# A change to a kernel

A Trainium2 kernel in raw Bass. Each change is traced through the code before it is run; then its result is given, and at the end why.

## The inputs

From the reference program:

~~~python
kernel_name = 'mk_metaformer_d2_conv_nchw512_r4_37a0b8'
~~~

The reference program's inputs, by name, type and shape:

~~~text
x: float32 [16, 128, 32, 32]
L0_conv_conv_w: float32 [128, 8, 3, 3]
L0_conv_bn1_gamma: float32 [128]
L0_conv_bn1_beta: float32 [128]
L0_conv_bn2_gamma: float32 [128]
L0_conv_bn2_beta: float32 [128]
L0_conv_prelu_a: float32 [128]
L0_ffn_W_router: float32 [128, 8]
L0_ffn_W1: float32 [8, 128, 512]
L0_ffn_b1: float32 [8, 512]
L0_ffn_W2: float32 [8, 512, 128]
L0_ffn_b2: float32 [8, 128]
L1_conv_w_v: float32 [16, 16, 8]
L1_conv_w1: float32 [8, 16, 8]
L1_conv_gn_gamma: float32 [64]
L1_conv_gn_beta: float32 [64]
L1_conv_w2: float32 [9, 8]
L1_conv_b2: float32 [9]
L1_ffn_gate_w: float32 [16, 128]
L1_ffn_gate_b: float32 [16]
L1_ffn_w1: float32 [16, 128, 64]
L1_ffn_w3: float32 [16, 128, 64]
L1_ffn_w2: float32 [16, 64, 128]
~~~

## The kernel

This version passes the check below. Parts that the changes do not touch are left out, as marked.

~~~python
from collections import namedtuple
from contextlib import ExitStack, contextmanager
import numpy as np
import concourse.bass as bass
from concourse import mybir
from concourse.alu_op_type import AluOpType as ALU
ACT = mybir.ActivationFunctionType
AX = mybir.AxisListType
F32, F16, BF16 = mybir.dt.float32, mybir.dt.float16, mybir.dt.bfloat16
I32, U32 = mybir.dt.int32, mybir.dt.uint32
IMAGES, C, SIDE = 16, 128, 32
PIX = SIDE * SIDE
TOKENS = IMAGES * PIX
HALF = 512
P = 128
TILES = TOKENS // P
FLIGHT = 4
# ... lines 18 to 21 left out
E0, H0 = 8, 512
# ... lines 23 to 28 left out
FIELD = 256
RING, OUTS, LANDINGS = 8, 8, 4
# ... lines 31 to 38 left out
BLOCK = 512
BT, BLOCKS = BLOCK // P, TOKENS // BLOCK
# ... lines 41 to 48 left out
WCOLS = 4 * H0 + C
EPS_C, EPS = 1e-6, 1e-5
REGION = TOKENS + SLOT
UNITS, UNIT_TILES = TOKENS // HALF, HALF // P
SPAN_UNITS = (2, 2, 2, 3, 3, 4, 4, 4, 4, 4)
SPANS, SPAN = len(SPAN_UNITS), max(SPAN_UNITS) * UNIT_TILES
SPAN_FIRST = [sum(SPAN_UNITS[:c]) for c in range(SPANS)]
SPAN_OF = [c for c in range(SPANS) for _ in range(SPAN_UNITS[c])]
ROW_UNITS, SENT_SETS = 12, 5
EARLY = 6
FIRST_TILES = sum(SPAN_UNITS[:EARLY + 1]) * UNIT_TILES + PAIRS
TABLES_AT, BIAS_AT, ROWS_AT = 25, 24, 27
BASE_AT = {8 + 2 * e: e for e in range(E0)}
# ... lines 62 to 64 left out
PAIR_LIST = [(a, b) for a in range(E0) for b in range(a + 1, E0)]
# ... lines 66 to 74 left out
def wait_apart(engine, sem, value, passed):
    engine.wait_ge(sem, value)
# ... lines 77 to 79 left out
def setup_constants(nc, env, a):
    with ExitStack() as ctx:
# ... lines 82 to 92 left out
        def _(dve):
# ... lines 94 to 97 left out
            dve.memset(env.eps[:, 0:1], EPS_C).then_inc(cast, 1)
            dve.memset(env.eps[:, 1:2], EPS).then_inc(cast, 1)
            dve.memset(env.eps[:, 2:3], 0.0).then_inc(cast, 1)
            dve.memset(env.ones32[:, :], 1.0).then_inc(cast, 1)
            dve.wait_ge(cast, 7)
def chain(engine, sem):
    count = [0]
    def link(instruction):
        count[0] += 1
        instruction.then_inc(sem, 1)
        engine.wait_ge(sem, count[0])
    return link
def phase_norm0(nc, env, a):
    X, Y = env.X, env.Y
    with ExitStack() as ctx:
        sem = lambda n: ctx.enter_context(nc.semaphore(n))
        loaded = [sem(f"n0_loaded{q}") for q in range(2)]
        cent_ready, sq_ready, var_ready = sem("n0_cent_ready"), sem("n0_sq_ready"), sem("n0_var_ready")
        ln_ready, rstd_ready, norm_free = sem("n0_ln_ready"), sem("n0_rstd_ready"), sem("n0_norm_free")
        zeroed, stats = sem("n0_zeroed"), sem("n0_stats")
        sq = [ctx.enter_context(nc.sbuf_tensor(f"n0_sq{k}", [P, HALF], F32)) for k in range(FLIGHT)]
        rs = [ctx.enter_context(nc.sbuf_tensor(f"n0_rs{k}", [P, HALF], F32)) for k in range(FLIGHT)]
        bank = lambda i: env.psum[i // 2][:, i % 2 * HALF:(i % 2 + 1) * HALF]
        cent, var = [bank(k) for k in range(FLIGHT)], [bank(FLIGHT + k) for k in range(FLIGHT)]
# ... lines 122 to 144 left out
        def _(pe):
# ... lines 146 to 149 left out
            def unit(i, k, last):
                pe.wait_ge(sq_ready, i * FLIGHT + k + 1)
                pe.matmul(var[k], env.avg[:, :], sq[k][:, :], start=True, stop=True).then_inc(var_ready, 1)
# ... lines 153 to 160 left out
        def _(act):
            def square(n, k):
                act.wait_ge(cent_ready, n + 1)
                act.activation(sq[k][:, :], cent[k], ACT.Square).then_inc(sq_ready, 1)
            def unit(i, k, last):
# ... lines 166 to 169 left out
                act.activation(rs[k][:, :], var[k], ACT.Ln, bias=env.eps[:, 0:1], scale=1.0).then_inc(ln_ready, 1)
                act.wait_ge(ln_ready, n + 1)
                act.activation(rs[k][:, :], rs[k][:, :], ACT.Exp, scale=-0.5).then_inc(rstd_ready, 1)
# ... lines 173 to 177 left out
        def _(dve):
            dve.sem_inc(norm_free, FLIGHT)
            def unit(i, k, last):
                n = i * FLIGHT + k
                dve.wait_ge(rstd_ready, n + 1)
# ... lines 183 to 187 left out
def phase_conv(nc, env, a):
    Y, CONV, par = env.Y, env.CONV, env.par
    with ExitStack() as ctx:
        sem = lambda n: ctx.enter_context(nc.semaphore(n))
        sb = lambda n, s, d=F32: ctx.enter_context(nc.sbuf_tensor(n, s, d))
        w_loaded, w_sign, w_spread, w_turned, w_ready = (sem(f"cv_w_{x}") for x in ("loaded", "sign", "spread", "turned", "ready"))
        var1, rs1, coef1, border = sem("cv_var1"), sem("cv_rs1"), sem("cv_coef1"), sem("cv_border")
        sign_ready, conv_ready, evac_free, stats, steps, asteps = (sem(f"cv_{x}") for x in
            ("sign_ready", "conv_ready", "evac_free", "stats", "steps", "asteps"))
        var2, rs2 = sem("cv_var2"), sem("cv_rs2")
# ... lines 198 to 214 left out
        def _(dve):
# ... lines 216 to 218 left out
            for k in range(TAPS):
                dve.tensor_tensor(
                    spread[:, k, :].rearrange("p (g i) -> p g i", i=GROUP_IN),
                    sg[:, :].rearrange("p (i k) -> p k i", k=TAPS)[:, k:k + 1, :].broadcast_to([P, C // GROUP_IN, GROUP_IN]),
                    env.mask_group[:, :].unsqueeze(2).broadcast_to([P, C // GROUP_IN, GROUP_IN]),
# ... lines 224 to 227 left out
            dve.tensor_tensor(B1, b1, tmp, ALU.subtract).then_inc(coef1, 1)
# ... lines 229 to 237 left out
            link(dve.tensor_scalar(dev[:, :], cw[:, :], wmean, None, ALU.subtract))
# ... lines 239 to 257 left out
            link(dve.tensor_tensor(B2, b2, tmp, ALU.subtract))
        @block.scalar
        def _(act):
# ... lines 261 to 266 left out
            link(act.activation(lnv1, vari1, ACT.Ln, bias=env.eps[:, 1:2], scale=1.0))
            act.activation(rstd1, lnv1, ACT.Exp, scale=-0.5).then_inc(rs1, 1)
            act.wait_ge(coef1, 1)
            act.wait_ge(border, 2)
            def sign(n, q):
                act.wait_ge(evac_free, n + 1)
                act.activation(padded[q][:, 1:1 + SIDE, 1:1 + SIDE],
                               image(Y, n).rearrange("p (h w) -> p h w", w=SIDE), ACT.Sign, bias=B1, scale=A1)\
                   .then_inc(sign_ready, 1)
            def evacuate(n, q):
                act.wait_ge(conv_ready, n + 1)
                act.activation(image(CONV, n), env.psum[2 + q][:, :], ACT.Copy).then_inc(evac_free, 1)
# ... lines 279 to 287 left out
            link(act.activation(wln, wss, ACT.Ln, scale=1.0 / (GROUP_IN * TAPS - 1)))
            act.activation(wrs, wln, ACT.Exp, scale=-0.5).then_inc(rs1, 1)
            act.wait_ge(var2, 1)
            link(act.activation(lnv2, sv, ACT.Ln, bias=env.eps[:, 1:2], scale=1.0))
            act.activation(rstd2, lnv2, ACT.Exp, scale=-0.5).then_inc(rs2, 1)
# ... lines 293 to 317 left out
def experts0(nc, env, ctx, tables, weights_ready, early_rows, all_rows, pad, turn_later, take_later):
    W, Y = env.weights, env.Y
    sem = lambda n: ctx.enter_context(nc.semaphore(n))
    taken = [0]
    def view(cols, dtype=F32):
        size = cols if dtype in (F32, U32) else cols // 2
        first, taken[0] = taken[0], taken[0] + size
        part = Y[:, first:first + size]
        return part if dtype is F32 else part.bitcast(dtype)
    landed = [sem(f"m0_landed{k}") for k in range(RING // 2)]
    rows_ready, turned, x_ready, xl_ready = sem("m0_rows_ready"), sem("m0_turned"), sem("m0_x_ready"), sem("m0_xl_ready")
    h_ready, hi_ready, h_split, y_ready = ([sem(f"m0_{n}{e}") for e in range(2)] for n in ("h_ready", "hi_ready", "h_split", "y_ready"))
    part_ready, out_ready, result_free = (sem(f"m0_{n}") for n in ("part_ready", "out_ready", "result_free"))
    stored, ready = [sem(f"m0_stored{k}") for k in range(LANDINGS)], sem("m0_ready")
# ... lines 332 to 342 left out
    at = lambda i: bass.ds(i % RING, 1)
    gate = lambda i, g: rows[:, at(i), C + g:C + g + 1].rearrange("p k c -> p (k c)")
    count = lambda engine, k, low, high: engine.value_load(env.totals[0:1, k:k + 1], min_val=low, max_val=high)
    def experts_sync(sp):
        def group(j, pads, base=0):
            def announce(k):
                sp.wait_ge(landed[k % (RING // 2)], j * 32 + (16 if k < RING // 2 else 32))
                sp.sem_inc(rows_ready, 1)
# ... lines 351 to 375 left out
        pool.indirect_dma_start(env.yt, bass.IndirectOffsetOnAxis(ap=token[:, k:k + 1], axis=0), result[:, k, :], None,
                                bounds_check=TOKENS - 1, oob_is_err=False).then_inc(stored[k % LANDINGS], 16)
# ... lines 378 to 392 left out
    def experts_tensor(pe):
        def turn_rows(i):
            pe.wait_ge(rows_ready, i + 1)
            pe.wait_ge(x_ready, i + 1)
            pe.wait_ge(xl_ready, i + 1)
            for part_ in range(2):
                mm = pe.matmul(turn[part_],
                               halves[:, at(i), part_ * C:(part_ + 1) * C].rearrange("p k c -> p (k c)"), idh[:, :], start=True, stop=True)
            mm.then_inc(turned, 1)
        def up(i, e, expert):
            w = W[:, expert * WCOLS:(expert + 1) * WCOLS]
            pe.wait_ge(x_ready, i + 2)
            for m in range(KM):
# ... lines 406 to 408 left out
                high, low = w[:, m * P:(m + 1) * P], w[:, H0 + m * P:H0 + (m + 1) * P]
                pe.matmul(out, high, xh, start=True, stop=False)
                pe.matmul(out, low, xh, start=False, stop=False)
# ... lines 412 to 416 left out
        def down(i, e, expert):
# ... lines 418 to 423 left out
            for k in range(KM):
                cols = slice(k * P, (k + 1) * P)
                high, low = w[:, 2 * H0 + k * P:2 * H0 + (k + 1) * P], w[:, 3 * H0 + k * P:3 * H0 + (k + 1) * P]
                pe.matmul(y[e], hh[e][:, cols], high, start=(k == 0), stop=False)
                pe.matmul(y[e], hh[e][:, cols], low, start=False, stop=False)
# ... lines 429 to 447 left out
        for entry in range(ENTRIES):
# ... lines 449 to 451 left out
            if entry % 2 == 0:
                word = pe.value_load(env.words[0:1, entry // 2:entry // 2 + 1], min_val=0, max_val=FIELD ** 3 - 1)
                first, final = word % FIELD, word // FIELD % FIELD
            else:
                first, final = word // FIELD % FIELD + 1, word // FIELD ** 2
            with maybe_loop(pe, first, final) as i:
                tile(i, pair, pair)
            tile(final, pair, following)
    def experts_scalar(act):
        def take(i):
            act.wait_ge(turned, i + 1)
            if not isinstance(i, int) or i > 0:
                act.wait_ge(h_ready[1], i * 2)
            act.activation(xh[0:C - 1, :], turn[0][0:C - 1, :], ACT.Copy).then_inc(x_ready, 1)
# ... lines 466 to 478 left out
        def tile(i):
# ... lines 480 to 482 left out
            act.activation(part[:, :], y[0], ACT.Copy, scale=gate(i, 0)).then_inc(part_ready, 1)
# ... lines 484 to 501 left out
    def experts_vector(dve):
        def take(i):
            dve.wait_ge(turned, i + 1)
# ... lines 505 to 507 left out
        def low(i, e, h):
            cols = part_cols[h]
            dve.wait_ge(hi_ready[e], i * 2 + h + 1)
            dve.scalar_tensor_tensor(hl[e][:, cols], hidden[e][h], 0.0, hh[e][:, cols], ALU.max, ALU.subtract).then_inc(h_split[e], 1)
        take(0)
        take_later(dve)
        for e in range(2):
            for h in range(2):
                low(0, e, h)
        take(1)
        def tile(i):
            low(i + 1, 0, 0)
            take(i + 2)
            low(i + 1, 0, 1)
            low(i + 1, 1, 0)
            low(i + 1, 1, 1)
# ... lines 524 to 536 left out
        with dve.Fori(early, total) as i:
            tile(i)
        for k in range(OUTS - 1):
            i = total + k
            dve.wait_ge(result_free, i + 1)
            dve.tensor_scalar(token[:, bass.ds(i % OUTS, 1)], env.lane, 0.0, float(TOKENS), ALU.mult, ALU.add).then_inc(out_ready, 1)
    return Programs(experts_sync, send, experts_gpsimd, experts_tensor, experts_scalar, prepare, experts_vector, result_free)
def phase_tokens0(nc, env, a):
    X, Y, CONV, par, W = env.X, env.Y, env.CONV, env.par, env.weights
    with ExitStack() as ctx:
        sem = lambda n: ctx.enter_context(nc.semaphore(n))
# ... lines 548 to 555 stand in the diff
        sent, padded = [sem(f"d0_sent{k}") for k in range(SENT_SETS)], [sem(f"d0_padded{k}") for k in range(2)]
        tables = sem("r0_tables")
        w_loaded, based, high, low = sem("w0_loaded"), sem("w0_based"), sem("w0_high"), sem("w0_low")
        wr, both = sb("t0_wr", [P, E0]), sb("t0_both", [P, C + E0])
        mix_u, mix_r = sb("t0_mix_u", [P, P]), sb("t0_mix_r", [P, P])
        edge = sb("t0_edge", [P, 2])
# ... lines 562 to 568 stand in the diff
        v = {k: sb(f"r0_{k}", [P, SPAN])[:, :] for k in
             ("top1", "top2", "rev1", "rev2", "gap", "ex", "g1", "g2", "swap", "hi", "lo", "pid", "rank")}
        spent = [k[:, :, :].rearrange("p t e -> p (t e)") for k in (l, hit, l2)]
        named = Y[:, E0 * H0 - 2 * P:E0 * H0]
        at = [0]
        def cut(n):
            at[0] += n
            return named[:, at[0] - n:at[0]]
        tiles1, cum1, first1, work = (cut(PAIRS) for _ in range(4))
        from0, later, base2, from2 = cut(PAIRS + 1), cut(LATER + 1), cut(LATER), cut(LATER + 1)
        lane2, eights, table, inside = cut(1), cut(1), cut(2), cut(1)
        cum2, first2, delta2 = spent[0][:, 0:LATER + 1], spent[1][:, 0:LATER], spent[2][:, 0:LATER]
        whole1, whole2, whole8 = work.bitcast(I32), spent[0][:, LATER + 1:LATER + 1 + PAIRS].bitcast(I32), eights.bitcast(I32)
        words2, ends = spent[1][0:1, LATER:LATER + PAIRS // 2], Y[0:1, E0 * H0 - 3 * P:E0 * H0 - 3 * P + PAIRS].bitcast(I32)
        last_row = Y[:, 0:E0 * H0]
        raw = Y[:, E0 * H0:E0 * 3 * H0].rearrange("p (e n) -> p e n", e=E0)
        rest0 = E0 * 3 * H0
        b2, rest = (Y[0:E0, rest0 + k * C:rest0 + (k + 1) * C] for k in range(2))
        parts = [Y[0:E0, rest0 + (4 + k) * C // 2:rest0 + (5 + k) * C // 2].bitcast(BF16) for k in range(3)]
        biasrow = W[:, :].rearrange("p (e n) -> p e n", n=WCOLS)[:, :, 4 * H0:4 * H0 + C].bitcast(BF16)
        halves = rows[:, :, :].rearrange("p t c -> p (t c)").bitcast(F16).rearrange("p (t c) -> p t c", t=ROW_UNITS * UNIT_TILES)
        mixture = [env.psum[0][:, k * HALF:(k + 1) * HALF] for k in range(2)]
        turned = env.psum[1:3]
        prefix, spare = env.psum[3][:, 0:(SPAN + 1) * PAIRS], env.psum[3][:, HALF:PIX]
        A2, B2, alpha = par[:, 7:8], par[:, 8:9], par[:, 4:5]
        rest_alpha, bias = edge[:, 0:1], edge[:, 1:2]
        half = lambda buf, n: buf[:, n * HALF:(n + 1) * HALF]
        place = lambda j: j // 2 * HALF + j % 2 * (C + E0)
        tiles_of = lambda n: turned[n % 2][:, :].rearrange("p (b q) -> p b q", b=2)[:, :, 0:2 * (C + E0)]\
            .rearrange("p b (s c) -> p b s c", s=2)
        by_bank = lambda ap: ap.rearrange("p (b s) c -> p b s c", b=2)
        block = ctx.enter_context(nc.Block())
        def rows_of(n):
            first = n % ROW_UNITS * UNIT_TILES
            return halves[:, first:first + UNIT_TILES, :]
        def tiles_in(c):
            return SPAN_UNITS[c] * UNIT_TILES
        def span_rows(c):
            first = SPAN_FIRST[c] % ROW_UNITS * UNIT_TILES
            return rows[:, first:first + tiles_in(c), :]
        def slots_of(c):
            return slice(SPAN_FIRST[c] * UNIT_TILES, SPAN_FIRST[c] * UNIT_TILES + tiles_in(c))
        def sent_by(c):
            return sum(tiles_in(k) for k in range(c % SENT_SETS, c + 1, SENT_SETS)) * 16
        def rows_free(engine, c):
            for n in range(SPAN_FIRST[c], SPAN_FIRST[c] + SPAN_UNITS[c]):
                if n >= ROW_UNITS and (n == SPAN_FIRST[c] or SPAN_OF[n - ROW_UNITS] != SPAN_OF[n - 1 - ROW_UNITS]):
                    earlier = SPAN_OF[n - ROW_UNITS]
                    engine.wait_ge(sent[earlier % SENT_SETS], sent_by(earlier))
        def step_at(n, long_step, short_step):
            done = [c for c in range(SPANS) if SPAN_FIRST[c] + SPAN_UNITS[c] - 1 + (long_step if SPAN_UNITS[c] == 4 else short_step) == n]
# ... lines 620 to 633 left out
        def weights_ready(pe):
            pe.wait_ge(low, 2 * E0)
            pe.wait_ge(w_loaded, 16 * (E0 + 5))
        def turn_later(pe):
            pe.wait_ge(counted, 3)
            pe.transpose(turned[1][0:1, HALF:HALF + P], table[:, 1:2], env.idf[:, :]).then_inc(counted, 1)
        def take_later(dve):
            dve.wait_ge(counted, 4)
            dve.tensor_scalar(env.row_table[:, P:2 * P], turned[1][0:1, HALF:HALF + P], float(SLOT), None, ALU.mult).then_inc(tables, 1)
        experts = experts0(nc, env, ctx, tables, weights_ready, early_rows, all_rows, pad, turn_later, take_later)
        @block.sync
        def _(sp):
            sp.dma_start(wr[:, :], a["w_router"]).then_inc(wr_loaded, 16)
            sp.dma_start(env.xg[0:SLOT, :], env.zero[:, :]).then_inc(padded[0], 16)
            sp.wait_ge(sum_ready, E0 * H0 // HALF)
            sp.dma_start(last_row, a["w1_last"]).then_inc(w_loaded, 16)
            for e in range(E0):
                sp.wait_ge(sum_ready, E0 * H0 // HALF + (e + 1) * 2 * H0 // HALF)
# ... lines 652 to 654 left out
            sp.wait_ge(w_loaded, 16 * (E0 + 1))
            sp.dma_start(b2, a["b2"].rearrange("o (e c) -> (o e) c", e=E0)).then_inc(w_loaded, 16)
            sp.wait_ge(based, E0 + 1)
            for k in range(3):
                sp.wait_ge(w_loaded, 16 * (E0 + 2 + k))
# ... lines 660 to 662 left out
        def _(pe):
            pe.wait_ge(wr_loaded, 16)
            pe.matmul(spare[:, 0:E0], env.cen[:, :], wr[:, :], start=True, stop=True).then_inc(wr_turned, 1)
# ... lines 666 to 674 left out
            def turn(n):
                pe.wait_ge(x_ready, n + 1)
                if n >= 2:
                    pe.wait_ge(taken, n - 1)
                for j in range(UNIT_TILES):
                    at = n * HALF + j * P
                    mm = pe.matmul(turned[n % 2][:, place(j):place(j) + C + E0], X[:, at:at + P], both[:, :], start=True, stop=True)
                mm.then_inc(rows_ready, 1)
            def ranks(c, part):
                m = tiles_in(c)
                if part == 0:
                    pe.wait_ge(summed, c + 1)
                    pe.matmul(prefix[:, 0:(m + 1) * PAIRS], env.idf[:, :], seen[:, :].unsqueeze(1).broadcast_to([P, m + 1, PAIRS]),
# ... lines 688 to 690 left out
                for t in range(0, 6) if part == 0 else range(6, m):
                    mm = pe.matmul(prefix[:, (t + 1) * PAIRS:(m + 1) * PAIRS], env.ones16[:, :],
                                   hot[:, t:t + 1, :].broadcast_to([P, m - t, PAIRS]), start=False, stop=(t == m - 1))
# ... lines 694 to 712 left out
        def _(act):
            act.preload_act_table_set("natural_log_exp_and_others")
            act.wait_ge(coef, 1)
            def positive(n):
                act.wait_ge(sum_ready, n + 1)
                if n >= 2:
                    act.wait_ge(mixed, n - 1)
                act.activation(r[n % 2][:, :], u[n % 2][:, :], ACT.Relu, bias=B2, scale=1.0).then_inc(relu_ready, 1)
            def keep(n):
                act.wait_ge(mixed, n + 1)
                act.activation(half(X, n), mixture[n % 2], ACT.Identity, bias=bias, scale=1.0).then_inc(x_ready, 1)
            def square(n):
                act.wait_ge(rows_ready, n + 1)
# ... lines 726 to 745 stand in the diff
                act.activation(v["ex"][:, 0:m], v["gap"][:, 0:m], ACT.Exp).then_inc(exp_ready, 1)
            def round_weights(e):
                act.wait_ge(based, e + 1)
                act.wait_ge(sum_ready, min(UNITS, -(-(e + 1) * WCOLS // HALF)))
                at = e * WCOLS
                act.activation(W[:, at:at + H0], raw[:, e, 0:H0], ACT.Copy, scale=WSCALE).then_inc(high, 1)
                act.activation(W[:, at + 2 * H0:at + 3 * H0], raw[:, e, H0:2 * H0], ACT.Copy, scale=WSCALE).then_inc(high, 1)
            positive(0)
            positive(1)
            keep(0)
            for n in range(UNITS):
# ... lines 757 to 769 left out
        @block.vector
        def _(dve):
            link = chain(dve, steps)
            dve.memset(seen[:, :], 0.0).then_inc(summed, 1)
            dve.tensor_scalar(mix_u[:, :], env.idf[:, :], alpha, None, ALU.mult).then_inc(mats_ready, 1)
            link(dve.tensor_scalar(rest_alpha, alpha, -1.0, 1.0, ALU.mult, ALU.add))
            dve.tensor_scalar(mix_r[:, :], env.idf[:, :], rest_alpha, None, ALU.mult).then_inc(mats_ready, 1)
            dve.tensor_tensor(bias, alpha, B2, ALU.mult).then_inc(coef, 1)
            def residual(n):
                if n >= 2:
                    dve.wait_ge(mixed, n - 1)
# ... lines 781 to 791 stand in the diff
            taken_for = lambda c: (SPAN_FIRST[c] + SPAN_UNITS[c])
            def views(c):
                m = tiles_in(c)
                return {k: x[:, 0:m] for k, x in v.items()}, l[:, 0:m, :], hit[:, 0:m, :], l2[:, 0:m, :], hot[:, 0:m, :], m
            def choose(c):
                w, ls, hs, l2s, _, m = views(c)
                dve.wait_ge(taken, taken_for(c))
                link(dve.tensor_reduce(w["top1"], ls, AX.X, ALU.max))
                link(dve.tensor_tensor(hs, ls, over_e(w["top1"]), ALU.is_equal))
                link(dve.tensor_tensor(hs, hs, rev(m), ALU.mult))
                link(dve.tensor_reduce(w["rev1"], hs, AX.X, ALU.max))
# ... lines 803 to 805 left out
                dve.tensor_tensor(w["gap"], w["top2"], w["top1"], ALU.subtract).then_inc(gap_ready, 1)
            def pair(c):
# ... lines 808 to 813 left out
                dve.tensor_tensor(w["hi"], w["lo"], w["hi"], ALU.subtract)
                link(dve.tensor_scalar(w["pid"], w["lo"], -1.0, float(E0), ALU.mult, ALU.add))
                link(dve.scalar_tensor_tensor(w["pid"], w["lo"], float(E0 - 1), w["pid"], ALU.add, ALU.mult))
# ... lines 817 to 819 left out
                dve.tensor_tensor(hots, w["pid"].unsqueeze(2).broadcast_to([P, m, PAIRS]),
                                  env.pair_no.unsqueeze(1).broadcast_to([P, m, PAIRS]), ALU.is_equal).then_inc(hot_ready, 1)
            def share(c):
# ... lines 823 to 830 left out
                link(dve.tensor_tensor(w["lo"], w["g1"], w["g2"], ALU.subtract))
                link(dve.tensor_tensor(w["swap"], w["swap"], w["lo"], ALU.mult))
                dve.tensor_tensor(tail(0), w["g2"], w["swap"], ALU.add)
                link(dve.tensor_tensor(tail(1), w["g1"], w["swap"], ALU.subtract))
# ... lines 835 to 845 left out
            def base(e):
                dve.wait_ge(w_loaded, 16 * (e + 2))
                dve.tensor_tensor(raw[:, e, 0:H0], raw[:, e, 0:H0], last_row[:, e * H0:(e + 1) * H0], ALU.subtract).then_inc(based, 1)
            def low_weights(e):
                at = e * WCOLS
                dve.wait_ge(high, 2 * e + 2)
                for k in range(2):
                    dve.scalar_tensor_tensor(W[:, at + (2 * k + 1) * H0:at + (2 * k + 2) * H0], raw[:, e, k * H0:(k + 1) * H0], WSCALE,
                                             W[:, at + 2 * k * H0:at + (2 * k + 1) * H0], ALU.mult, ALU.subtract).then_inc(low, 1)
            def bias_parts():
                dve.wait_ge(w_loaded, 16 * (E0 + 2))
                link(dve.tensor_scalar(b2, b2, WSCALE ** 2, None, ALU.mult))
                link(dve.tensor_copy(parts[0], b2))
                link(dve.tensor_tensor(rest, b2, parts[0], ALU.subtract))
                link(dve.tensor_copy(parts[1], rest))
                link(dve.tensor_tensor(rest, rest, parts[1], ALU.subtract))
                link(dve.tensor_copy(parts[2], rest))
            def counts_to_words(words, cums, tiles, out):
                two = lambda x: x[0:1, :].rearrange("p (a b) -> p a b", b=2)
                link(dve.scalar_tensor_tensor(words, two(cums)[:, :, 0], float(FIELD + 1), two(tiles)[:, :, 0], ALU.mult, ALU.subtract))
                link(dve.scalar_tensor_tensor(words, two(cums)[:, :, 1], float(FIELD ** 2), words, ALU.mult, ALU.add))
                link(dve.tensor_scalar(out, words, -float(FIELD ** 2 + FIELD), None, ALU.add))
            def first_tables():
# ... lines 869 to 874 left out
                link(dve.tensor_tensor_scan(cum1, tiles1, env.eps[:, 2:3].broadcast_to([P, PAIRS]), 0.0, ALU.add, ALU.add))
                dve.tensor_copy(env.totals[:, 1:2], cum1[0:1, PAIRS - 1:PAIRS])
                counts_to_words(work[0:1, 0:PAIRS // 2], cum1, tiles1, env.words[:, 0:PAIRS // 2])
                dve.tensor_tensor(first1, cum1, tiles1, ALU.subtract)
                link(dve.scalar_tensor_tensor(from0[:, 1:], seen_early[:, :], float(SLOT), env.pair_no, ALU.is_ge, ALU.mult))
                link(dve.tensor_scalar(base2[:, 0:8], from0[:, 1 + PAIRS - 8:], float(REGION // SLOT), None, ALU.mult))
                link(dve.scalar_tensor_tensor(from0[:, 1:], from0[:, 1:], float(REGION // SLOT), first1, ALU.mult, ALU.subtract))
                link(dve.tensor_tensor(work, from0[:, 1:], from0[:, 0:PAIRS], ALU.subtract))
# ... lines 883 to 894 left out
            def later_tables():
# ... lines 896 to 900 left out
                link(dve.tensor_tensor(later[:, 9:], later[:, 9:], full[:, :], ALU.subtract))
                link(dve.tensor_scalar(later[:, 9:], later[:, 9:], 1.0, None, ALU.max))
                link(dve.tensor_tensor_scan(cum2, later, env.eps[:, 2:3].broadcast_to([P, LATER + 1]), 0.0, ALU.add, ALU.add))
# ... lines 904 to 907 left out
                link(dve.tensor_tensor(first2, cum2[:, 1:], later[:, 1:], ALU.subtract))
                link(dve.tensor_tensor(from2[:, 1:], base2, first2, ALU.subtract))
                link(dve.tensor_tensor(delta2, from2[:, 1:], from2[:, 0:LATER], ALU.subtract))
# ... lines 911 to 916 left out
            dve.tensor_copy(both[:, C:C + E0], spare[:, 0:E0]).then_inc(mats_ready, 1)
# ... lines 918 to 945 left out
            choose(SPANS - 1)
            pair(SPANS - 1)
            share(SPANS - 1)
            route(SPANS - 1)
            later_tables()
            experts.vector(dve)
        @block.gpsimd
        def _(pool):
            pool.sem_inc(experts.result_free, OUTS)
            def scatter(c, t):
                at = SPAN_FIRST[c] * UNIT_TILES + t
# ... lines 957 to 963 stand in the diff
                if unit < UNITS and t % 4 == 0:
                    pool.wait_ge(sq_ready, unit * UNIT_TILES + 1)
                if unit + 1 < UNITS and t % 4 == 2:
                    pool.wait_ge(x_ready, unit + 2)
            for c in range(SPANS - 2):
                known(c)
                for t in range(tiles_in(c)):
                    keep_pace(c, t)
                    scatter(c, t)
            known(SPANS - 2)
            rest = [(c, t) for c in (SPANS - 2, SPANS - 1) for t in range(tiles_in(c))]
# ... lines 975 to 982 left out
def phase_involution(nc, env, a, out):
    X, par = env.X, env.par
    with ExitStack() as ctx:
        names = ("gathered0 gathered1 turned x_added cent_ready sq_ready var_ready ln_ready rstd_ready y_ready t_ready v_ready "
                 "padded_ready e2_ready group_ready group_taken gvar_ready gln_ready grstd_ready gain_ready coef_ready "
                 "tf_ready relu_ready split_ready tap_ready product_ready summed pool_summed pool_joined own_joined w_loaded w_ready border sent").split()
        S = {n: ctx.enter_context(nc.semaphore(f"iv_{n}")) for n in names}
        sb = lambda n, s, d=F32: ctx.enter_context(nc.sbuf_tensor(f"iv_{n}", s, d))
# ... lines 991 to 994 left out
        sq, rs, y = (sb(n, [P, PIX]) for n in ("sq", "rs", "y"))
# ... lines 996 to 1022 left out
        def _(sp):
# ... lines 1024 to 1026 left out
            def reload(n, q):
                sp.wait_ge(S["turned"], n * 2 + 2)
# ... lines 1029 to 1049 left out
        def _(pool):
# ... lines 1051 to 1058 left out
            pool.tensor_tensor(wb[0:64, :, :], w2[0:64, :, :], wa[0:64, :, :], ALU.subtract).then_inc(S["w_ready"], 1)
# ... lines 1060 to 1085 left out
        def _(pe):
            def turn(n, q, h):
# ... lines 1088 to 1095 left out
                mm.then_inc(S["turned"], 1)
# ... lines 1097 to 1101 left out
            def variance(n, h):
                pe.wait_ge(S["sq_ready"], n * 2 + h + 1)
                pe.wait_ge(S["split_ready"], n + 1)
                pe.matmul(D[0][:, halves[h]], env.avg[:, :], sq[:, halves[h]], start=True, stop=True).then_inc(S["var_ready"], 1)
# ... lines 1106 to 1132 left out
            def body(n, q, ahead):
                first = isinstance(n, int) and n == 0
                tap(n, q, 0)
                if first:
# ... lines 1137 to 1144 left out
                if not first:
# ... lines 1146 to 1149 left out
                if not first:
# ... lines 1151 to 1179 left out
        def _(act):
            act.preload_act_table_set("natural_log_exp_and_others")
            def square(n, h):
                act.wait_ge(S["cent_ready"], n * 2 + h + 1)
                act.activation(sq[:, halves[h]], cent[h], ACT.Square).then_inc(S["sq_ready"], 1)
            def rstd(n, h):
# ... lines 1186 to 1188 left out
                act.activation(part, D[0][:, halves[h]], ACT.Ln, bias=env.eps[:, 0:1], scale=1.0).then_inc(S["ln_ready"], 1)
                act.wait_ge(S["ln_ready"], j)
                act.activation(part, part, ACT.Exp, scale=-0.5).then_inc(S["rstd_ready"], 1)
            def values(n, q):
                if not isinstance(n, int) or n > 0:
                    act.wait_ge(S["product_ready"], n * TAPS - TAPS + 2)
                for h in range(2):
                    act.wait_ge(S["v_ready"], n * 2 + h + 1)
                    act.activation(xv[q][:, 1 + 16 * h:17 + 16 * h, 1:1 + SIDE], D[1][:, halves[h]].rearrange("p (h w) -> p h w", w=SIDE),
                                   ACT.Copy).then_inc(S["padded_ready"], 1)
            def moments(n):
                act.wait_ge(S["t_ready"], n + 1)
                act.activation(unread[0][:, :], D[0][:, :], ACT.Copy, scale=1.0 / PIX, accum_out=t[:, 0:1]).then_inc(S["e2_ready"], 1)
                act.activation(unread[1][:, :], D[0][:, :], ACT.Square, scale=PIX ** -0.5, accum_out=t[:, 1:2]).then_inc(S["e2_ready"], 1)
            def coefficients(n):
                act.wait_ge(S["group_ready"], n + 1)
                act.activation(t[:, 4:6], D[1][:, 0:2], ACT.Copy, scale=-1.0).then_inc(S["group_taken"], 1)
                act.wait_ge(S["group_taken"], n + 1)
                act.activation(t[:, 7:8], t[:, 4:5], ACT.Identity, bias=t[:, 5:6], scale=t[:, 4:5]).then_inc(S["gvar_ready"], 1)
                act.wait_ge(S["gvar_ready"], n + 1)
                act.activation(t[:, 8:9], t[:, 7:8], ACT.Ln, bias=env.eps[:, 1:2], scale=-1.0).then_inc(S["gln_ready"], 1)
                act.wait_ge(S["gln_ready"], n + 1)
                act.activation(t[:, 9:10], t[:, 8:9], ACT.Exp, scale=-0.5).then_inc(S["grstd_ready"], 1)
                act.wait_ge(S["grstd_ready"], n + 1)
                act.activation(t[:, 10:11], t[:, 9:10], ACT.Copy, scale=gn[:, 0:1]).then_inc(S["gain_ready"], 1)
                act.wait_ge(S["gain_ready"], n + 1)
                act.activation(t[:, 11:12], t[:, 4:5], ACT.Identity, bias=gn[:, 1:2], scale=t[:, 10:11]).then_inc(S["coef_ready"], 1)
            def relu(n, q):
                act.wait_ge(S["coef_ready"], n + 1)
                act.activation(D[0][:, :], D[0][:, :], ACT.Relu, bias=t[:, 11:12], scale=t[:, 10:11]).then_inc(S["tf_ready"], 1)
                act.wait_ge(S["tf_ready"], n + 1)
                act.activation(ct[q][:, :], D[0][:, :], ACT.Copy).then_inc(S["relu_ready"], 1)
            def norm(n):
                for h in range(2):
                    square(n, h)
                for h in range(2):
                    rstd(n, h)
# ... lines 1226 to 1243 left out
        def _(dve):
# ... lines 1245 to 1247 left out
            def add_x(n, h):
                dve.wait_ge(S["turned"], n * 2 + h + 1)
                dve.tensor_tensor(half(X, n, h), D[1][:, 0:HALF], half(X, n, h), ALU.add).then_inc(S["x_added"], 1)
            def norm(n, h):
                dve.wait_ge(S["rstd_ready"], n * 2 + h + 1)
# ... lines 1253 to 1255 left out
            def split(n, q):
                dve.wait_ge(S["relu_ready"], n + 1)
                dve.tensor_tensor(ct[q][64:128, :], D[0][64:128, :], ct[q][64:128, :], ALU.subtract).then_inc(S["split_ready"], 1)
# ... lines 1259 to 1277 left out
            def body(n, q, ahead):
                first = isinstance(n, int) and n == 0
                for k in range(TAPS):
                    product(n, q, k)
                    if first and k < 2:
# ... lines 1283 to 1303 left out
def phase_gate1(nc, env, a):
    X, XN, WT = env.X, env.XN, env.WT
    with ExitStack() as ctx:
        names = ("gate_loaded w_loaded w_ready cleared cent_ready sq_ready var_ready ln_ready rs_ready xn_ready kept logits_ready ex_ready "
                 "sel_ready rank_ready ranked wp_ready w_turned wt_ready steps ends_ready decided").split()
        S = {n: ctx.enter_context(nc.semaphore(f"g1_{n}")) for n in names}
        sb = lambda n, s, d=F32: ctx.enter_context(nc.sbuf_tensor(f"g1_{n}", s, d))
        gate_w, gate_b, before_mask = sb("gate_w", [P, E1]), sb("gate_b", [P, E1]), sb("before_mask", [P, G1, G1])
        sq, rs, xs = ([sb(f"{n}{q}", [P, BLOCK]) for q in range(2)] for n in ("sq", "rs", "xs"))
# ... lines 1313 to 1316 left out
        place, keep = sb("place", [P, BT, G1]), sb("keep", [P, BT, G1])
        sel = sb("sel", [P, BT, G1], BF16)
        total, taken, room, need = sb("total", [P, BT]), sb("taken", [P, G1]), sb("room", [P, G1]), sb("need", [P, G1])
# ... lines 1320 to 1322 left out
        cent, var, logits = ([env.psum[i][:, q * HALF:(q + 1) * HALF] for q in range(2)] for i in range(3))
        rank = env.psum[3][:, 0:BT * G1].rearrange("p (s g) -> p s g", g=G1)
        tot, turned = env.psum[3][:, BT * G1:BT * G1 + G1], env.psum[3][:, HALF:PIX]
        loads = [(gate_w[:, :], a["gate_w"]), (gate_b[:, :], a["gate_b"].broadcast_to([P, E1])),
                 (before_mask[:, :, :], a["k_before"].broadcast_to([P, G1, G1]))]
# ... lines 1328 to 1332 left out
        def blocks(engine, body, last=None):
# ... lines 1334 to 1354 left out
        def _(pe):
# ... lines 1356 to 1358 left out
            def variance(n, q):
                pe.wait_ge(S["sq_ready"], n + 1)
                pe.matmul(var[q], env.avg[:, :], sq[q][:, :], start=True, stop=True).then_inc(S["var_ready"], 1)
# ... lines 1362 to 1368 left out
            def ranks(n):
                pe.wait_ge(S["sel_ready"], n + 1)
                pe.wait_ge(S["ranked"], n + 2)
                pe.matmul(rank, env.idf[:, :], taken[:, :].unsqueeze(1).broadcast_to([P, BT, G1]), start=True, stop=False)
# ... lines 1373 to 1379 left out
            def turn_weights(n):
                pe.wait_ge(S["wp_ready"], n + 1)
                pe.wait_ge(S["wt_ready"], n + 1)
                for s in range(BT):
                    mm = pe.matmul(turned[:, s * P:(s + 1) * P], parts[:, s, :], env.idb[:, :], start=True, stop=True)
# ... lines 1385 to 1398 left out
        def _(act):
# ... lines 1400 to 1403 left out
            def norm(n, q):
                act.wait_ge(S["cent_ready"], n + 1)
                act.activation(sq[q][:, :], cent[q], ACT.Square).then_inc(S["sq_ready"], 1)
                act.wait_ge(S["var_ready"], n + 1)
                act.activation(rs[q][:, :], var[q], ACT.Ln, bias=env.eps[:, 1:2], scale=1.0).then_inc(S["ln_ready"], 1)
                act.wait_ge(S["ln_ready"], n + 1)
                act.activation(rs[q][:, :], rs[q][:, :], ACT.Exp, scale=-0.5).then_inc(S["rs_ready"], 1)
                act.wait_ge(S["xn_ready"], n + 3)
                act.activation(cols(XN, n % BLOCKS), xs[q][:, :], ACT.Copy).then_inc(S["kept"], 1)
                act.wait_ge(S["logits_ready"], n + 1)
                act.wait_ge(S["ranked"], n + 1)
                act.activation(scores[q][:, :, :, :].rearrange("p s g e -> p (s g e)"), logits[q][:, 0:BT * E1], ACT.Exp, scale=-1.0)\
                    .then_inc(S["ex_ready"], 1)
            def take_weights(n):
                act.wait_ge(S["w_turned"], n + 2)
                act.activation(cols(WT, n), turned, ACT.Copy).then_inc(S["wt_ready"], 1)
# ... lines 1420 to 1425 left out
        def _(dve):
            dve.sem_inc(S["ranked"], 2)
            dve.sem_inc(S["xn_ready"], 2)
            wide = lambda ap: ap.unsqueeze(3).broadcast_to([P, BT, G1, 2])
# ... lines 1430 to 1436 left out
            def select(n, q):
# ... lines 1438 to 1441 left out
                step(n, 2, dve.tensor_tensor(biased[:, :, :, :].rearrange("p s g e -> p s (g e)"),
                                             scores[q][:, :, :, :].rearrange("p s g e -> p s (g e)"),
                                             gate_b[:, :].unsqueeze(1).broadcast_to([P, BT, E1]), ALU.add))
                step(n, 3, dve.tensor_tensor(group[:, :, :], biased[:, :, :, 0], biased[:, :, :, 1], ALU.add))
                own = group[:, :, :].unsqueeze(3).broadcast_to([P, BT, G1, G1])
                other = group[:, :, :].unsqueeze(2).broadcast_to([P, BT, G1, G1])
# ... lines 1448 to 1450 left out
                step(n, 6, dve.tensor_tensor(flat(tie), flat(tie), mask16[:, :, :].rearrange("p g h -> p (g h)")
                                             .unsqueeze(1).broadcast_to([P, BT, G1 * G1]), ALU.mult))
                step(n, 7, dve.tensor_tensor(flat(above), flat(above), flat(tie), ALU.add))
                step(n, 8, dve.tensor_reduce(place[:, :, :], above[:, :, :, :], AX.X, ALU.add))
                dve.tensor_scalar(sel[:, :, :], place[:, :, :], float(TOP_G), None, ALU.is_lt).then_inc(S["sel_ready"], 1)
# ... lines 1456 to 1459 left out
            def weigh(n, q):
                dve.wait_ge(S["rank_ready"], n + 1)
                step(n, 12, dve.scalar_tensor_tensor(keep[:, :, :], rank, float(CAP), total[:, :].unsqueeze(2).broadcast_to([P, BT, G1]),
# ... lines 1463 to 1485 left out
            dve.memset(taken[:, :], 0.0).then_inc(S["decided"], 1)
# ... lines 1487 to 1502 left out
def phase_experts1(nc, env, a, out):
    X, XN, WT, served = env.X, env.XN, env.WT, env.served
    with ExitStack() as ctx:
        names = "up_ready sig_steps mid_ready down_ready x_done sent".split()
        S = {n: ctx.enter_context(nc.semaphore(f"e1_{n}")) for n in names}
        sb = lambda n, s, d=F32: ctx.enter_context(nc.sbuf_tensor(f"e1_{n}", s, d))
# ... lines 1509 to 1551 left out
        def _(act):
            act.preload_act_table_set("natural_log_exp_and_others")
            last = act.value_load(served[0:1, G1:G1 + 1], min_val=G1, max_val=G1 * BLOCKS)
            with act.Fori(0, last) as i:
                for q in range(2):
                    j, s = i * 6 + q * 3, sig[q]
                    act.wait_ge(S["up_ready"], j + 1)
                    act.activation(s[:, :], A[q], ACT.Exp, scale=-1.0).then_inc(S["sig_steps"], 1)
                    act.wait_ge(S["sig_steps"], j + 1)
                    act.activation(s[:, :], s[:, :], ACT.Ln, bias=env.ones32[:, 0:1], scale=1.0).then_inc(S["sig_steps"], 1)
                    act.wait_ge(S["sig_steps"], j + 2)
                    act.activation(s[:, :], s[:, :], ACT.Exp, scale=-1.0).then_inc(S["sig_steps"], 1)
# ... lines 1564 to 1597 left out
def build(nc, a, out):
    env = Env()
    with ExitStack() as ctx:
        sb = lambda n, s, d=F32: ctx.enter_context(nc.sbuf_tensor(n, s, d))
        env.X = sb("X", [P, TOKENS])
        env.cen, env.avg, env.idf = sb("cen", [P, P]), sb("avg", [P, P]), sb("idf", [P, P])
        env.ltri, env.ones16, env.idb = sb("ltri", [P, P], BF16), sb("ones16", [P, P], BF16), sb("idb", [P, P], BF16)
        env.ones32 = sb("ones32", [P, 1])
        env.small = sb("small", [P, SMALL])
        env.mask_group = env.small[:, 0:16]
        env.rev = env.small[:, 16:24]
        env.pair_no = env.small[:, 24:24 + PAIRS]
        env.lane = env.small[:, 52:53]
        env.par, env.eps = sb("par", [P, 9]), sb("eps", [P, 3])
        env.slot, env.totals = sb("slot", [P, TILES], U32), sb("totals", [1, 2], I32)
        env.row_table = sb("row_table", [1, 2 * P], I32)
        env.token_no = env.small[:, SMALL - TILES:SMALL]
        env.words = sb("words", [1, ENTRIES // 2], I32)
        env.zero = sb("zero_row", [P, ROW])
        env.passed = ctx.enter_context(nc.semaphore("passed"))
        env.bnst = sb("bnst", [P, IMAGES * 12])
        env.psum = [ctx.enter_context(nc.psum_tensor(f"ps{i}", [P, 2 * HALF], F32)) for i in range(4)]
        xg = nc.dram_tensor("dispatched", ((PAIRS + 1) * REGION, ROW), F32, kind="Internal").ap()
        yt = nc.dram_tensor("expert_out", (TOKENS, C), F32, kind="Internal").ap()
        env.xg, env.yt = xg, yt
# ... lines 1623 to 1708 left out
~~~

## The check

Each version is built for the chip and then run in the instruction-level simulator with its race detector on. The run must end, and the outputs must be finite and agree with the reference within bounds. A version can fail by a data race, a semaphore race, a deadlock, NaN or inf, wrong values, a read of memory that it has not written, or a refusal by the build. The simulator fills memory that was never written with NaN and refuses most reads of bytes that still belong to an earlier tile. The race detector takes semaphore waits and drains, with what follows from them, as order. Queue order serves between TensorE's matmuls and transposes, except in the row-tile case below; on another engine it does not order a compute instruction's write after an earlier compute instruction's read, whatever the distance. It also counts as data races, when nothing orders them, two engines on one PSUM bank and 32-partition quadrant, reads included; two matmuls from different row tiles of one tiling mode into one bank and quadrant; and two Pool instructions in which different Q7 cores both read or both write the same 16 partitions, the cores being counted from each operand's start partition. A wait on an engine's compute instruction covers its earlier compute instructions. Most reads of SBUF or PSUM bytes last written under another tensor's name are refused, padding included.

## Change 1, to the kernel above

~~~diff
--- before.py
+++ after.py
@@ -548,8 +548,8 @@
         sb = lambda n, s, d=F32: ctx.enter_context(nc.sbuf_tensor(n, s, d))
         wr_loaded, wr_turned, mats_ready, coef = sem("t0_wr_loaded"), sem("t0_wr_turned"), sem("t0_mats_ready"), sem("t0_coef")
         sum_ready, relu_ready, mixed, x_ready = sem("t0_sum_ready"), sem("t0_relu_ready"), sem("t0_mixed"), sem("t0_x_ready")
-        rows_ready, sq_ready, ln_ready, rstd_ready, scaled = (sem(f"t0_{x}") for x in
-            ("rows_ready", "sq_ready", "ln_ready", "rstd_ready", "scaled"))
+        rows_ready, sq_ready, ln_ready, rstd_ready = (sem(f"t0_{x}") for x in
+            ("rows_ready", "sq_ready", "ln_ready", "rstd_ready"))
         normed, taken, steps = sem("t0_normed"), sem("t0_taken"), sem("t0_steps")
         hot_ready, prefix_ready, gap_ready, exp_ready = (sem(f"r0_{x}") for x in ("hot_ready", "prefix_ready", "gap_ready", "exp_ready"))
         routed, summed, counted, ends_ready = sem("r0_routed"), sem("r0_summed"), sem("r0_counted"), sem("r0_ends_ready")
@@ -562,7 +562,7 @@
         u = [sb(f"t0_u{k}", [P, HALF]) for k in range(2)]
         r = [sb(f"t0_r{k}", [P, HALF]) for k in range(2)]
         rows = sb("d0_rows", [P, ROW_UNITS * UNIT_TILES, ROW])
-        sq, var, rstd = sb("t0_sq", [P, UNIT_TILES, C]), sb("t0_var", [P, UNIT_TILES]), sb("t0_rstd", [P, UNIT_TILES])
+        sq, var, rstd = sb("t0_sq", [P, UNIT_TILES, C]), sb("t0_var", [P, UNIT_TILES]), sb("t0_rstd", [P, 2, UNIT_TILES])
         l, hit, l2 = (sb(f"r0_{x}", [P, SPAN, E0]) for x in ("l", "hit", "l2"))
         hot = sb("r0_hot", [P, SPAN, PAIRS], BF16)
         seen, seen_early, full = sb("r0_seen", [P, PAIRS]), sb("r0_seen_early", [P, PAIRS]), sb("r0_full", [P, PAIRS])
@@ -726,20 +726,21 @@
                 for j in range(UNIT_TILES):
                     act.activation(sq[:, j, :], turned[n % 2][:, place(j):place(j) + C], ACT.Square, accum_out=var[:, j:j + 1]).then_inc(sq_ready, 1)
             def normalize(n):
+                scale = rstd[:, n % 2, :]
                 act.wait_ge(sq_ready, (n + 1) * UNIT_TILES)
-                act.activation(rstd[:, :], var[:, :], ACT.Ln, bias=env.eps[:, 1:2], scale=1.0 / C).then_inc(ln_ready, 1)
+                if n >= 2:
+                    act.wait_ge(taken, n - 1)
+                act.activation(scale, var[:, :], ACT.Ln, bias=env.eps[:, 1:2], scale=1.0 / C).then_inc(ln_ready, 1)
                 act.wait_ge(ln_ready, n + 1)
-                act.activation(rstd[:, :], rstd[:, :], ACT.Exp, scale=-0.5).then_inc(rstd_ready, 1)
-                act.wait_ge(rstd_ready, n + 1)
-                for j in range(UNIT_TILES):
-                    at = turned[n % 2][:, place(j):place(j) + C + E0]
-                    act.activation(at, at, ACT.Copy, scale=rstd[:, j:j + 1]).then_inc(scaled, 1)
+                act.activation(scale, scale, ACT.Exp, scale=-0.5).then_inc(rstd_ready, 1)
                 c = SPAN_OF[n]
                 if n == SPAN_FIRST[c]:
                     rows_free(act, c)
                     act.activation(span_rows(c)[:, :, C + 2], env.token_no[:, slots_of(c)], ACT.Copy)
-                act.wait_ge(scaled, (n + 1) * UNIT_TILES)
-                act.activation(by_bank(rows_of(n)[:, :, 0:C]), tiles_of(n)[:, :, :, 0:C], ACT.Copy).then_inc(normed, 1)
+                act.wait_ge(rstd_ready, n + 1)
+                for j in range(UNIT_TILES):
+                    act.activation(rows_of(n)[:, j, 0:C], turned[n % 2][:, place(j):place(j) + C], ACT.Copy, scale=scale[:, j:j + 1])\
+                       .then_inc(normed, 1)
             def shares(c):
                 act.wait_ge(gap_ready, c + 1)
                 m = tiles_in(c)
@@ -781,11 +782,15 @@
                 dve.scalar_tensor_tensor(u[n % 2][:, :], half(CONV, n), A2, half(Y, n), ALU.mult, ALU.add).then_inc(sum_ready, 1)
             def scores(n):
                 first = (n - SPAN_FIRST[SPAN_OF[n]]) * UNIT_TILES
-                dve.wait_ge(normed, n + 1)
-                dve.tensor_copy(by_bank(l[:, first:first + UNIT_TILES, :]), tiles_of(n)[:, :, :, C:C + E0])
+                scale = rstd[:, n % 2, :]
+                dve.wait_ge(normed, (n + 1) * UNIT_TILES)
+                dve.tensor_tensor(by_bank(l[:, first:first + UNIT_TILES, :]), tiles_of(n)[:, :, :, C:C + E0],
+                                  by_bank(scale.unsqueeze(2).broadcast_to([P, UNIT_TILES, E0])), ALU.mult)
                 at = rows_of(n)
-                dve.tensor_tensor(by_bank(at[:, :, C:2 * C]), tiles_of(n)[:, :, :, 0:C], by_bank(at[:, :, 0:C]), ALU.subtract)\
-                   .then_inc(taken, 1)
+                for j in range(UNIT_TILES):
+                    low = dve.scalar_tensor_tensor(at[:, j, C:2 * C], turned[n % 2][:, place(j):place(j) + C], scale[:, j:j + 1], at[:, j, 0:C],
+                                                   ALU.mult, ALU.subtract)
+                low.then_inc(taken, 1)
             over_e = lambda x: x.unsqueeze(2).broadcast_to([P, x.shape[1], E0])
             rev = lambda m: env.rev.unsqueeze(1).broadcast_to([P, m, E0])
             flat = lambda x: x.rearrange("p t e -> p (t e)")
@@ -957,7 +962,7 @@
                 pool.indirect_dma_start(env.xg, bass.IndirectOffsetOnAxis(ap=env.slot[:, at:at + 1], axis=0),
                                         span_rows(c)[:, t, :], None).then_inc(sent[c % SENT_SETS], 16)
             def known(c):
-                pool.wait_ge(normed, SPAN_FIRST[c] + SPAN_UNITS[c])
+                pool.wait_ge(normed, (SPAN_FIRST[c] + SPAN_UNITS[c]) * UNIT_TILES)
                 wait_apart(pool, routed, c + 1, env.passed)
             def keep_pace(c, t):
                 unit = SPAN_FIRST[c] + SPAN_UNITS[c] - 1 + (4 if SPAN_UNITS[c] == 4 else 2) + t // 4
~~~

### Trace

1. The diff, hunk by hunk.
 - Semaphore `scaled` is dropped from the tuple.
 - `t0_rstd` grows from [P, 4] to [P, 2, 4], 16 bytes more per partition.
 - `normalize(n)` (ScalarE): `scale = rstd[:, n % 2, :]`, a new wait on `taken`, no in-place scaling of `turned` in PSUM, and four Copy activations with `scale[:, j:j + 1]` that each increment `normed`.
 - `scores(n)` (VectorE): waits `normed` at `(n + 1) * UNIT_TILES`, multiplies scores by a broadcast `scale`, and forms the low half with four `scalar_tensor_tensor`; the last increments `taken`.
 - `known(c)` (Pool): its `normed` target is multiplied by `UNIT_TILES`.

2. Names and space. `scaled` was incremented and awaited only in the removed lines among those printed; the omitted ranges cannot be searched. The local `low` in `scores` shadows the semaphore `low`, but assignment inside `scores` binds only there; `low_weights` and `weights_ready` still see the semaphore. The growth is 16 bytes, and the SBUF total cannot be formed.

3. Counts on `normed`. TOKENS = 16384 and HALF = 512, so UNITS = 32 and UNIT_TILES = 4. Unit 0 leaves `normed` at 4, unit 1 at 8, unit 15 at 64, unit 31 at 128. `scores(0)` waits 4, `scores(15)` 64, `scores(31)` 128. `known(0)` waits (0 + 2) * 4 = 8, which is units 0 and 1; `known(9)`, with first unit 28 and 4 units, would wait 128. All printed waits match, and only ScalarE increments it. `taken` still rises by one per unit, so `taken_for(c)` and PE's `pe.wait_ge(taken, n - 1)` keep their meaning.

4. Can the new `act.wait_ge(taken, n - 1)` deadlock? For n = 2 it needs `taken` 1, from `scores(0)`. ScalarE has already passed `sq_ready` 12 by then, whose squares waited `rows_ready` 3, and PE's `turn(2)` waited `taken` 1 itself. For n = 31 it is `taken` 30, already required by `turn(31)`. The new wait is therefore implied by an earlier one and cannot add a cycle.

5. Is the `rstd` slot safe against its readers? Slot n % 2 is written by Ln(n) and Exp(n). Its earlier readers are ScalarE's Exp of unit n-2, which works in place, its four copies of unit n-2 and VectorE's five instructions of `scores(n-2)`. Queue order alone would not serve for ScalarE's write after its own read. `taken` at n-1 comes from the last low instruction of `scores(n-2)`, which covers the earlier VectorE reads, and that function began with `normed` at (n-1)*4, so the four ScalarE copies had finished. For n = 2: `taken` 1 follows `normed` 4. Ln after Exp of n-2 is a write after write, settled by `act.wait_ge(rstd_ready, n + 1)` in the earlier call. For n = 0 and 1 the slots are fresh.

6. Is the read of `scale` after Exp ordered? ScalarE waits `ln_ready` n+1 before Exp, and `rstd_ready` n+1 before the copies; that wait merely moved below the token copy, which does not read `rstd`. VectorE's wait on `normed` covers the earlier Exp on the same engine. While VectorE reads slot 0 for unit 2, ScalarE may write slot 1 for unit 3: disjoint bytes.

7. What went with the removed `scaled` waits? They ordered in-place PSUM writes before the Copy that read them. Those writes are gone, so PSUM keeps the raw PE result. `var` is read by Ln, then overwritten by a later `square`; `act.wait_ge(ln_ready, n + 1)` still stands in the same place. `sq_ready` is still awaited before Ln.

8. PSUM banks. `turned[n % 2]` is `env.psum[1]` or `env.psum[2]`, two 2 KiB banks each; `place` gives columns 0, 136, 512 and 648, so each tile's 136 columns stay within a bank. The Trainium skill states that any two engines on one bank and quadrant collide, reads included. In unit n ScalarE reads all four tiles, and VectorE starts only at `normed` (n+1)*4, when the fourth copy is complete. Then PE's `turn(n + 2)` waits `taken` n+1, on the final low instruction. Could ScalarE be back on the same banks early? Its `square(n + 2)` needs `rows_ready` n+3, from that PE turn. Unit n+1 is on the other tensor. No overlap remains.

9. Row buffer order. The token copy and the four high copies follow `rows_free(act, c)` at the first unit of a span, as the old single copy did. The low writes follow `normed`. Pool's wait on `normed` covers the token copy, which precedes that unit's copies on ScalarE. The low half is read by the scatter only after `routed`; `choose(c)` waits `taken_for(c)`, so `taken` stands behind the routing that printed lines place after it.

10. Operand legality. The ScalarE copy reads fp32 PSUM [P, 128], takes a [P, 1] fp32 SBUF scale and writes fp16 into SBUF. `scalar_tensor_tensor` has one PSUM tensor, one SBUF tensor, and a [P, 1] scalar at its own dtype; the skill's limit is one PSUM tensor input, and it is kept. All SBUF operands start at partition 0, so the different-quadrant hang does not arise. The `tensor_tensor` shapes: output `l` as [P, 2, 2, 8], `tiles_of` [P, 2, 2, 8], and scale [P, 4] to [P, 4, 8] with step 0, then split (b s) to [P, 2, 2, 8]. One PSUM input, one SBUF.

11. Values. High = fp16(x * scale); low = x * scale minus that high, rounded to fp16. The tile order agrees: tile j is `place(j)`, and `rows_of(n)[:, j]` matches b = j // 2, s = j % 2. Column j of `scale` comes from `var[:, j:j + 1]`, the square of the same tile. Scores use the same fp32 product that was formerly stored in PSUM, with at most a rounding difference.

12. Weighing. No printed line leaves an access unordered or a count stale. The riskiest new access is VectorE's read of the `rstd` slot against the Ln two units later, closed by `act.wait_ge(taken, n - 1)`. The remaining risk is a `normed` wait in an omitted range, on which nothing is assumed. The version is expected to pass.

Verdict before the run: it passes the check (chance of passing: 90 in 100).

### Result

The version passed the check. It also gave the right result on a Trainium2 chip.

## Why change 1 passed

A near version failed with a data race:

~~~text
PsumBankConflict: PSUM bank conflict (core 0): Activation READ(ps1) and the earlier DVE READ(ps1) both use PSUM bank 2, partitions 0-31, and nothing orders them: the earlier instruction is DVE instruction #145 and engine Activation is only synchronized with DVE instructions through #143.
Prior Instruction I-15655 : DVE TensorTensor wait:S[t0_rstd_ready]>=1 out=[dt.float32@r0_l_set:[[128, 128], [1, 32]]] in=[dt.float32@ps1_set+128:[[1024, 128], [512, 2], [136, 2], [1, 8]], dt.float32@t0_rstd_set:[[8, 128], [1, 4], [0, 8]]] op=AluOpType.mult 
[cut]
~~~

From that version to this one:

~~~diff
--- before.py
+++ after.py
@@ -784,10 +784,9 @@
                 first = (n - SPAN_FIRST[SPAN_OF[n]]) * UNIT_TILES
                 scale = rstd[:, n % 2, :]
-                dve.wait_ge(rstd_ready, n + 1)
+                dve.wait_ge(normed, (n + 1) * UNIT_TILES)
                 dve.tensor_tensor(by_bank(l[:, first:first + UNIT_TILES, :]), tiles_of(n)[:, :, :, C:C + E0],
                                   by_bank(scale.unsqueeze(2).broadcast_to([P, UNIT_TILES, E0])), ALU.mult)
                 at = rows_of(n)
                 for j in range(UNIT_TILES):
-                    dve.wait_ge(normed, n * UNIT_TILES + j + 1)
                     low = dve.scalar_tensor_tensor(at[:, j, C:2 * C], turned[n % 2][:, place(j):place(j) + C], scale[:, j:j + 1], at[:, j, 0:C],
                                                    ALU.mult, ALU.subtract)
@@ -964,5 +963,5 @@
                                         span_rows(c)[:, t, :], None).then_inc(sent[c % SENT_SETS], 16)
             def known(c):
-                pool.wait_ge(normed, SPAN_FIRST[c] + SPAN_UNITS[c])
+                pool.wait_ge(normed, (SPAN_FIRST[c] + SPAN_UNITS[c]) * UNIT_TILES)
                 wait_apart(pool, routed, c + 1, env.passed)
             def keep_pace(c, t):
~~~

The place most likely to break was `turned[n % 2]` in PSUM, which ScalarE and VectorE both read, as they did before the change: the copies into `rows_of(n)` and the reads in `scores(n)`. `dve.wait_ge(normed, (n + 1) * UNIT_TILES)` keeps them apart. `normed` reaches (n + 1) * 4 only when ScalarE's fourth copy of the unit has finished, so VectorE starts on a tensor that ScalarE has left. ScalarE returns to it in `square(n + 2)`, after `rows_ready` n + 3, which follows PE's wait for `taken` n + 1.

The near version waited `dve.wait_ge(rstd_ready, n + 1)` instead. At n = 0 the `TensorTensor` waits `t0_rstd_ready` at 1 and reads `ps1`, which is `turned[0]`, at column offset 128. Nothing orders ScalarE's copies against it. The message names an Activation read of `ps1` in bank 2, partitions 0-31; the Activation instruction is cut, and is likely a copy of unit 0. Its per-tile wait on `normed` n * 4 + j + 1 would also let VectorE read tile 0 while ScalarE copies tile 1 from the same bank; the printed message does not report that pair.

The deciding rule, two engines on one bank and quadrant, reads included, is in the message and in the Trainium skill's PSUM page.

The trace in hindsight. Step 8 decided it: it found that VectorE "starts only at `normed` (n+1)*4", and traced ScalarE's return through `rows_ready` n+3 and PE's wait for `taken` n+1. The near version's message confirms that this was the exposed place. Step 12 named the `rstd` slot as the riskiest access; that closes as step 5 says, but the failing run points at the PSUM reads of step 8. The counts of step 3 recount correctly: 4 for unit 0, 64 for unit 15, 128 for unit 31, and 8 for `known(0)`. Steps 2 and 12 left open uses of `scaled` or `normed` in omitted lines; the pass settles that none breaks the check.

To carry over. When a change makes two engines read the same PSUM tile directly, check that the second engine's wait covers the first engine's last read of that bank and quadrant, since reads collide too, and not merely the moment its other operand is ready.
